# A change to a kernel

A Trainium2 kernel in Tile for eight cores. Each change is traced through the code before it is run; then its result is given, and at the end why.

## The inputs

From the reference program:

~~~python
kernel_name = 'mk_recurrent_d1_jaxref_r8_216fce'
_drawn_inputs = setup_float32
def setup_float32(seed: int=0):
    np.random.seed(seed)
    _w = jnp.asarray
    def _L0_attn_setup():
        import jax, jax.numpy as jnp
        import numpy as np
        B, T, C, H = (2, 256, 256, 16)
        HD = C // H
        BASE = 10000.0
        def _rope_tables(seq_len, d):
            p = jnp.arange(d // 2, dtype=jnp.float32)
            theta = jnp.power(BASE, -2.0 ** p / d)
            pos = jnp.arange(1, seq_len + 1, dtype=jnp.float32)[:, None]
            c = pos * theta
            ang = jnp.concatenate([c, c], axis=-1)
            return (jnp.cos(ang), jnp.sin(ang))
        def _rope(x):
            d = x.shape[-1]
            cos, sin = _rope_tables(x.shape[-2], d)
            half = d // 2
            x_rot = jnp.concatenate([-x[..., half:], x[..., :half]], axis=-1)
            return x * cos + x_rot * sin
        key = jax.random.key(0)
        k1, k2, k3 = jax.random.split(key, 3)
        x = jax.random.normal(k1, (B, T, C), dtype=jnp.float32)
        Wqkv = jax.random.normal(k2, (3 * C, C), dtype=jnp.float32) * 0.02
        bqkv = jnp.zeros((3 * C,), dtype=jnp.float32)
        Wo = jax.random.normal(k3, (C, C), dtype=jnp.float32) * 0.02
        bo = jnp.zeros((C,), dtype=jnp.float32)
        return {'x': x, 'Wqkv': Wqkv, 'bqkv': bqkv, 'Wo': Wo, 'bo': bo}
    _L0_attn_in = _L0_attn_setup()
    def _L0_ffn_setup():
        import math
        import jax, jax.numpy as jnp
        import numpy as np
        DIM = 256
        RANK = 8
        B, T = (4, 512)
        def _orthogonal(key, n):
            a = jax.random.normal(key, (n, n), dtype=jnp.float32)
            q, r = jnp.linalg.qr(a)
            q = q * jnp.sign(jnp.diagonal(r))[None, :]
            return q
        key = jax.random.key(0)
        kx, kf = jax.random.split(key)
        x = jax.random.normal(kx, (B, T, DIM), dtype=jnp.float32)
        fkeys = jax.random.split(kf, RANK)
        factors = jnp.stack([_orthogonal(fkeys[r], DIM) * (r + 1) ** (-0.5) for r in range(RANK)])
        bias = jnp.zeros((DIM,), dtype=jnp.float32)
        return {'x': x, 'factors': factors, 'bias': bias}
    _L0_ffn_in = _L0_ffn_setup()
    _d = {'L0_attn_x': _L0_attn_in['x'], 'L0_attn_Wqkv': _L0_attn_in['Wqkv'], 'L0_attn_bqkv': _L0_attn_in['bqkv'], 'L0_attn_Wo': _L0_attn_in['Wo'], 'L0_attn_bo': _L0_attn_in['bo'], 'L0_ffn_factors': _L0_ffn_in['factors'], 'L0_ffn_bias': _L0_ffn_in['bias']}
    _x0 = _d['L0_attn_x']
    _d['L0_attn_x'] = jax.random.normal(jax.random.fold_in(jax.random.key(0), 1), (4, 512, 256), dtype=_x0.dtype)
    del _x0
    return _d
def setup_float32(seed=0):
    import zlib
    import numpy as np
    out = dict(_drawn_inputs(seed))
    spreads = {'L0_attn_bqkv': (0.0, 0.754), 'L0_attn_bo': (0.0, 0.397), 'L0_ffn_bias': (0.0, 0.8)}
    factors = {'L0_attn_Wqkv': 8.0, 'L0_attn_Wo': 4.974}
    for name, (base, spread) in spreads.items():
        noise = np.random.default_rng([zlib.crc32(name.encode()), seed]).standard_normal(out[name].shape)
        drawn = base * np.exp(spread * noise) if base else spread * noise
        out[name] = jnp.asarray(drawn.astype(out[name].dtype))
    for name, factor in factors.items():
        out[name] = (out[name] * factor).astype(out[name].dtype)
    return out
def setup_inputs():
    return {k: jnp.asarray(v).astype(jnp.bfloat16) for k, v in setup_float32(0).items()}
~~~

## The kernel

This version passes the check below. Lines that stand in the diff are not repeated here, as marked.

~~~python
import numpy as np
import ml_dtypes
import concourse.bass as bass
from concourse import mybir
from concourse.libnrt import PhysicalAddress, get_dma_mask_from_physical, logical_to_physical_core_id
F32 = mybir.dt.float32
BF = mybir.dt.bfloat16
F16 = mybir.dt.float16
AF = mybir.ActivationFunctionType
OP = mybir.AluOpType
AX = mybir.AxisListType
PSUM = bass.MemoryType.PSUM
POOL = mybir.EngineType.Pool
MROW = 22
def input_shard_spec():
    return {"L0_attn_x": (("core_a", "core_b"), None, None)}
def _consts():
    ident = np.eye(128)
    sel = np.zeros((128, 256))
    for h in range(8):
        base = (h // 4) * 128 + (h % 4) * 32
        for e in range(16):
            sel[h * 16 + e, base + e] = 1.0
        for d in range(8):
            sel[h * 16 + d + 8, base + 16 + d] = -1.0
            sel[h * 16 + d, base + 16 + d + 8] = 1.0
    for j in range(8):
        sel[:, 32 * j + MROW] = 0.0
    dup = np.zeros((128, 128))
    for a in range(128):
        for b in range(128):
            if a // 32 == b // 32 and a % 16 == b % 16 and a % 32 != MROW and b % 32 != MROW:
# ... lines 33 to 39 stand in the diff
    c = (pos * theta).astype(np.float32)
    ang = np.concatenate([c, c], axis=-1).astype(np.float64)
    tab = np.zeros((128, 512))
    for j in range(4):
# ... lines 44 to 57 stand in the diff
    here = int(arm) % 128
    return (PhysicalAddress.from_phys(phys, node_id=arm.node_id_4), get_dma_mask_from_physical(here, phys),
            bin(get_dma_mask_from_physical(phys, here)).count("1"))
def kernel(tc, ins, outs):
    nc = tc.nc
    x = ins["L0_attn_x"]
    wqkv, bqkv = ins["L0_attn_Wqkv"], ins["L0_attn_bqkv"]
# ... lines 65 to 213 stand in the diff
                    nc.tensor.matmul(hps[:, tp], lhs.rearrange("p q o -> p (q o)"), fsum[:, cc], start=(cc == 0), stop=False)
                nc.tensor.matmul(hps[:, tp], ones[:], fbr[:], start=False, stop=True)
            nc.scalar.activation(th[:], hps[:], AF.Tanh, scale=0.5)
# ... lines 217 to 320 stand in the diff
~~~

## The check

Each version is built for the chip and then run in the instruction-level simulator with its race detector on. The run must end, and the outputs must be finite and agree with the reference within bounds. A version can fail by a data race, a semaphore race, a deadlock, NaN or inf, wrong values, a read of memory that it has not written, or a refusal by the build. The simulator fills memory that was never written with NaN and refuses most reads of bytes that still belong to an earlier tile. Tile gives a tile its slot at its first write; tiles of one tag take their slots in the order in which the code first writes them, while other ready work may be reordered; a deadlock over slots is found when the kernel is built.

## Change 1, to the kernel above

~~~diff
--- before.py
+++ after.py
@@ -33,7 +33,9 @@
                 dup[a, b] = 0.25
     q = np.arange(128)
     mask = np.where(q[None, :] > q[:, None], -1.0e30, 0.0)
-    main = np.concatenate([ident, sel, dup, mask], axis=1).astype(ml_dtypes.bfloat16)
+    neg = np.zeros((128, 4))
+    neg[MROW::32, 2:] = -1.0
+    main = np.concatenate([ident, sel, dup, mask, neg], axis=1).astype(ml_dtypes.bfloat16)
     p = np.arange(8, dtype=np.float32)
     theta = np.power(np.float32(10000.0), (-(np.float32(2.0) ** p) / np.float32(16))).astype(np.float32)
     pos = np.arange(1, 513, dtype=np.float32)[:, None]
@@ -44,14 +46,12 @@
         tab[32 * j:32 * j + 16] = np.cos(ang).T
         tab[32 * j + 16:32 * j + 32] = np.sin(ang).T
         tab[32 * j + MROW] = 1.0
-    cv = np.zeros((128, 4), dtype=np.float32)
-    cv[MROW::32, 2:] = -1.0
     perm = np.zeros((2, 128, 128))
     for par in range(2):
         for i in range(64):
             perm[par, 2 * i + par, i] = 1.0
             perm[par, 2 * i + 1 - par, 64 + i] = 1.0
-    return main, tab.astype(np.float16), cv, perm.astype(ml_dtypes.bfloat16)
+    return main, tab.astype(np.float16), perm.astype(ml_dtypes.bfloat16)
 def _peer(arm, r):
     base = arm.logical - arm.logical % 8
     phys = logical_to_physical_core_id(base + r, arm.node_id_4)
@@ -65,149 +65,143 @@
     wo, bo = ins["L0_attn_Wo"], ins["L0_attn_bo"]
     fac, fb = ins["L0_ffn_factors"], ins["L0_ffn_bias"]
     out = outs[0]
-    main_np, tab_np, cv_np, perm_np = _consts()
+    main_np, tab_np, perm_np = _consts()
     main_d = nc.inline_tensor(main_np, name="c_main")
     tab_d = nc.inline_tensor(tab_np, name="c_tab")
-    cv_d = nc.inline_tensor(cv_np, name="c_cv")
     perm_d = nc.inline_tensor(perm_np, name="c_perm")
     hp_g = nc.gpsimd.partition_id() % 2
     hp_t = nc.tensor.partition_id() % 2
     with tc.tile_pool(name="sb", bufs=1) as sb, \
-            tc.tile_pool(name="mm", bufs=3, space=PSUM) as pmm, \
-            tc.tile_pool(name="py", bufs=1, space=PSUM) as py, \
-            tc.tile_pool(name="pms", bufs=1, space=PSUM) as pms:
-        nc.scalar.preload_act_table(AF.Sqrt)
+            tc.tile_pool(name="p1", bufs=2, space=PSUM) as pp1, \
+            tc.tile_pool(name="p2", bufs=3, space=PSUM) as pp2, \
+            tc.tile_pool(name="pym", bufs=1, space=PSUM) as pym:
         xr = sb.tile([128, 4, 256], BF, name="xr")
+        cm = sb.tile([128, 644], BF, name="cm")
+        wr = sb.tile([128, 6, 256], BF, name="wr")
+        bcol = sb.tile([128, 6], BF, name="bcol")
+        tab = sb.tile([128, 512], F16, name="tab")
+        fr = sb.tile([128, 2, 8, 256], BF, name="fr")
+        wor = sb.tile([128, 2, 256], BF, name="wor")
+        fbr = sb.tile([1, 256], BF, name="fbr")
+        bor = sb.tile([1, 256], BF, name="bor")
+        perm = sb.tile([128, 128], BF, name="perm")
+        xq = sb.tile([128, 2, 256], BF, name="xq")
         xv = x.rearrange("one (t p) c -> p (one t) c", p=128)
         nc.sync.dma_start(out=xr[:, 0:2], in_=xv[:, 0:2])
-        cm = sb.tile([128, 640], BF, name="cm")
         nc.scalar.dma_start(out=cm[:], in_=main_d[:, :])
         nc.sync.dma_start(out=xr[:, 2:4], in_=xv[:, 2:4])
-        wr = sb.tile([128, 6, 256], BF, name="wr")
+        nc.scalar.dma_start(out=bcol[:], in_=bqkv.rearrange("(r p) -> p r", p=128), allow_slow_non_contiguous=True)
         nc.sync.dma_start(out=wr[:], in_=wqkv.rearrange("(r p) c -> p r c", p=128))
-        cv = sb.tile([128, 4], F32, name="cv")
-        nc.scalar.dma_start(out=cv[:], in_=cv_d[:, :])
-        bcol = sb.tile([128, 6], BF, name="bcol")
-        nc.scalar.dma_start(out=bcol[:], in_=bqkv.rearrange("(r p) -> p r", p=128), allow_slow_non_contiguous=True)
-        tab = sb.tile([128, 512], F16, name="tab")
-        nc.sync.dma_start(out=tab[:], in_=tab_d[:, :])
-        fr = sb.tile([128, 2, 8, 256], BF, name="fr")
-        for cc in range(2):
-            nc.sync.dma_start(out=fr[:, cc], in_=fac.rearrange("r (cc p) e -> cc p r e", p=128)[cc])
-        wor = sb.tile([128, 2, 256], BF, name="wor")
+        nc.scalar.dma_start(out=tab[:], in_=tab_d[:, :])
+        fv = fac.rearrange("r (cc p) e -> p cc r e", p=128)
+        for k in range(2):
+            for cc in range(2):
+                nc.sync.dma_start(out=fr[:, cc, 4 * k:4 * k + 4], in_=fv[:, cc, 4 * k:4 * k + 4])
         nc.sync.dma_start(out=wor[:], in_=wo.rearrange("(r p) c -> p r c", p=128))
-        fbr = sb.tile([1, 256], BF, name="fbr")
-        nc.scalar.dma_start(out=fbr[:], in_=fb[:].unsqueeze(0))
-        bor = sb.tile([1, 256], BF, name="bor")
-        nc.scalar.dma_start(out=bor[:], in_=bo[:].unsqueeze(0))
+        nc.gpsimd.dma_start(out=perm[:], in_=perm_d[bass.ds(hp_g, 1), :, :].rearrange("o p c -> p (o c)"))
+        for t2 in range(2):
+            nc.gpsimd.dma_start(
+                out=xq[64 * t2:64 * t2 + 64],
+                in_=x.rearrange("one (tp t2 q hh) c -> t2 q (one tp) hh c", tp=2, t2=2, hh=2)[t2][:, :, bass.ds(hp_g, 1), :].rearrange("q a o c -> q a (o c)"))
+        nc.gpsimd.dma_start(out=fbr[:], in_=fb[:].unsqueeze(0))
+        nc.gpsimd.dma_start(out=bor[:], in_=bo[:].unsqueeze(0))
         ident = cm[:, 0:128]
         sel = cm[:, 128:384]
         dup = cm[:, 384:512]
         mask = cm[:, 512:640]
+        neg = cm[:, 640:644]
+        ones = sb.tile([1, 128], BF, name="ones")
+        half = sb.tile([1, 128], BF, name="half")
+        mxp = [[sb.tile([128, 128], BF, name=f"mxp{t}{g}") for g in range(2)] for t in range(4)]
+        vt = sb.tile([128, 4, 8, 17], BF, name="vt")
+        maskw = sb.tile([128, 512], BF, name="maskw")
         eps = sb.tile([128, 1], F32, name="eps")
-        nc.vector.memset(eps[:], 1e-5)
-        ones = sb.tile([1, 128], BF, name="ones")
-        nc.gpsimd.memset(ones[:], 1.0)
-        half = sb.tile([1, 128], BF, name="half")
-        nc.gpsimd.memset(half[:], 0.5)
-        mxp = [[sb.tile([128, 128], BF, name=f"mxp{t}{g}") for g in range(2)] for t in range(4)]
-        for t in range(4):
+        gat = {1: sb.tile([128, 8, 256], BF, name="gat1"), 3: sb.tile([128, 8, 256], BF, name="gat3"), 0: sb.tile([128, 8, 256], BF, name="gat0")}
+        yr = {1: sb.tile([128, 64], BF, name="yr1"), 3: sb.tile([128, 128], BF, name="yr3"), 0: sb.tile([128, 64], BF, name="yr0")}
+        yt = {1: sb.tile([128, 2, 64], BF, name="yt1"), 3: sb.tile([128, 2, 128], BF, name="yt3"), 0: sb.tile([128, 2, 64], BF, name="yt0")}
+        nc.gpsimd.memset(maskw[:, 0:384], 0.0)
+        nc.gpsimd.tensor_copy(maskw[:, 384:512], mask)
+        nc.gpsimd.memset(vt[:, :, :, 16:17], 1.0)
+        for t in (1, 2, 3, 0):
             for g in range(2):
                 nc.gpsimd.memset(mxp[t][g][:], 0.0)
-        vt = sb.tile([128, 4, 8, 17], BF, name="vt")
-        nc.gpsimd.memset(vt[:, :, :, 16:17], 1.0)
-        gat = [sb.tile([128, 8, 256], BF, name=f"gat{t}") for t in range(4)]
-        for t in range(4):
-            nc.gpsimd.memset(gat[t][:], 0.0)
-        yr = [sb.tile([128, 64], BF, name=f"yr{t}") for t in range(4)]
-        perm = sb.tile([128, 128], BF, name="perm")
-        nc.gpsimd.dma_start(out=perm[:], in_=perm_d[bass.ds(hp_g, 1), :, :].rearrange("o p c -> p (o c)"))
-        xq = sb.tile([128, 2, 256], BF, name="xq")
-        for t2 in range(2):
-            nc.gpsimd.dma_start(
-                out=xq[64 * t2:64 * t2 + 64],
-                in_=x.rearrange("one (tp t2 q hh) c -> t2 q (one tp) hh c", tp=2, t2=2, hh=2)[t2][:, :, bass.ds(hp_g, 1), :].rearrange("q a o c -> q a (o c)"))
+        nc.gpsimd.memset(ones[:], 1.0)
+        nc.gpsimd.memset(half[:], 0.5)
+        for k in (1, 3, 0):
+            nc.gpsimd.memset(gat[k][:].bitcast(F32), 0.0)
         def wrow(s, cc):
             return wr[:, bass.ds(hp_t + 2 * s, 1), cc * 128:(cc + 1) * 128].rearrange("p o c -> p (o c)")
         wqk = sb.tile([128, 2, 2, 256], BF, name="wqk")
-        ps = pmm.tile([128, 2, 512], F32, tag="mm", name="ps")
-        for which in range(2):
-            for cc in range(2):
-                nc.tensor.matmul(ps[:, which, cc * 256:(cc + 1) * 256], wrow(which, cc), sel, start=True, stop=True)
-        nc.scalar.copy(wqk[:, 0].rearrange("p a b -> p (a b)"), ps[:, 0])
-        nc.vector.tensor_copy(wqk[:, 1].rearrange("p a b -> p (a b)"), ps[:, 1])
         wv = sb.tile([128, 2, 128], BF, name="wv")
         wot = sb.tile([128, 2, 256], BF, name="wot")
-        ps = pms.tile([128, 2, 128], BF, tag="ms", name="ps")
-        for cc in range(2):
-            nc.tensor.transpose(ps[:, cc], wrow(2, cc), ident)
-        nc.scalar.copy(wv[:], ps[:])
-        bps = pms.tile([128, 4], F32, tag="ms", name="bps")
-        for s in range(2):
-            for g in range(2):
-                nc.tensor.matmul(bps[:, 2 * s + g:2 * s + g + 1], sel[:, g * 128:(g + 1) * 128],
-                                 bcol[:, bass.ds(hp_t + 2 * s, 1)], start=True, stop=True)
         bpos = sb.tile([128, 4], F32, name="bpos")
-        nc.vector.tensor_tensor(bpos[:], bps[:], cv[:], OP.add)
         xn = sb.tile([128, 4, 256], BF, name="xn")
         st = sb.tile([128, 4, 6], F32, name="st")
         mv = sb.tile([128, 4, 2], F32, name="mv")
         rs = sb.tile([128, 4], F32, name="rs")
         xnt = sb.tile([128, 2, 512], BF, name="xnt")
-        for hf in range(2):
+        qs = sb.tile([128, 2, 512], BF, name="qs")
+        ks = sb.tile([128, 2, 512], BF, name="ks")
+        qd = sb.tile([128, 2, 512], BF, name="qd")
+        fsum = sb.tile([128, 2, 256], BF, name="fsum")
+        th = sb.tile([128, 2, 256], F32, name="th")
+        hh = sb.tile([128, 2, 256], F32, name="hh")
+        g2t = sb.tile([128, 2, 256], F32, name="g2t")
+        xg = sb.tile([128, 2, 256], F32, name="xg")
+        cb = sb.tile([128, 256], F32, name="cb")
+        junk = sb.tile([128, 512], BF, name="junk")
+        ym = pym.tile([128, 512], F32, name="ym")
+        fps = ym[:].rearrange("p (a b) -> p a b", a=2)
+        qp2 = ym[:, 136:392]
+        def stat(t):
+            nc.vector.bn_stats(st[:, t], xr[:, t])
+        def aggr(t):
+            nc.vector.bn_aggr(mv[:, t], st[:, t])
+        def rstd(hf):
             hs = slice(2 * hf, 2 * hf + 2)
-            for t in (2 * hf, 2 * hf + 1):
-                nc.vector.bn_stats(st[:, t], xr[:, t])
-                nc.vector.bn_aggr(mv[:, t], st[:, t])
             nc.scalar.activation(rs[:, hs], mv[:, hs, 1], AF.Sqrt, bias=eps[:])
             nc.vector.reciprocal(rs[:, hs], rs[:, hs])
-            for t in (2 * hf, 2 * hf + 1):
-                nc.vector.tensor_scalar(xn[:, t], xr[:, t], mv[:, t, 0:1], rs[:, t:t + 1], OP.subtract, OP.mult)
-            xp = pmm.tile([128, 2, 256], BF, tag="mm", name="xp")
+        def norm(t):
+            nc.vector.tensor_scalar(xn[:, t], xr[:, t], mv[:, t, 0:1], rs[:, t:t + 1], OP.subtract, OP.mult)
+        def xtr(hf):
+            xp = pp2.tile([128, 2, 256], BF, tag="s2", name="xp")
             for t in range(2):
                 for cc in range(2):
                     nc.tensor.transpose(xp[:, cc, t * 128:(t + 1) * 128], xn[:, 2 * hf + t, cc * 128:(cc + 1) * 128], ident)
             nc.scalar.copy(xnt[:, :, 256 * hf:256 * hf + 256], xp[:])
-        nc.scalar.preload_act_table(AF.Exp)
-        qs = sb.tile([128, 2, 512], BF, name="qs")
-        ks = sb.tile([128, 2, 512], BF, name="ks")
-        qd = sb.tile([128, 2, 512], BF, name="qd")
-        for hf in range(2):
+        def proj(s, hf):
             c = slice(256 * hf, 256 * hf + 256)
-            for s, dst in ((0, qs), (1, ks)):
-                pp = pmm.tile([128, 2, 512], F32, tag="mm", name="pp")
-                for g in range(2):
-                    for cc in range(2):
-                        nc.tensor.matmul(pp[:, g, 0:256], wqk[:, s, cc, g * 128:(g + 1) * 128], xnt[:, cc, c],
-                                         start=(cc == 0), stop=(cc == 1))
-                    nc.vector.scalar_tensor_tensor(dst[:, g, c], pp[:, g, 0:256], bpos[:, 2 * s + g:2 * s + g + 1], tab[:, c], OP.add, OP.mult)
-            qdp = pms.tile([128, 2, 256], F32, tag="ms", name="qdp")
+            pj = pp1.tile([128, 2, 512], F32, tag="s1", name="pj")
+            for g in range(2):
+                for cc in range(2):
+                    nc.tensor.matmul(pj[:, g, 0:256], wqk[:, s, cc, g * 128:(g + 1) * 128], xnt[:, cc, c],
+                                     start=(cc == 0), stop=(cc == 1))
+            return pj
+        def rope(s, hf, pj):
+            c = slice(256 * hf, 256 * hf + 256)
+            dst = (qs, ks)[s]
+            for g in range(2):
+                nc.vector.scalar_tensor_tensor(dst[:, g, c], pj[:, g, 0:256], bpos[:, 2 * s + g:2 * s + g + 1], tab[:, c], OP.add, OP.mult)
+        def double(hf):
+            c = slice(256 * hf, 256 * hf + 256)
+            qdp = pp2.tile([128, 2, 256], F32, tag="s2", name="qdp")
             for g in range(2):
                 nc.tensor.matmul(qdp[:, g], dup, qs[:, g, c], start=True, stop=True)
             nc.scalar.copy(qd[:, :, c], qdp[:])
-            vps = pms.tile([128, 2, 128], F32, tag="ms", name="vps")
+        def vproj(hf):
+            vps = pp2.tile([128, 2, 128], F32, tag="s2", name="vps")
             for kl in range(2):
                 kb = 2 * hf + kl
                 for cc in range(2):
                     nc.tensor.matmul(vps[:, kl], xnt[:, cc, kb * 128:(kb + 1) * 128], wv[:, cc], start=(cc == 0), stop=(cc == 1))
             nc.scalar.copy(vt[:, 2 * hf:2 * hf + 2, :, 0:16], vps[:].rearrange("p k (h d) -> p k h d", h=8))
-        g2t = sb.tile([128, 2, 256], F32, name="g2t")
-        xg = sb.tile([128, 2, 256], F32, name="xg")
-        def gate():
-            fsum = sb.tile([128, 2, 256], BF, name="fsum")
-            fps = pmm.tile([128, 2, 256], F32, tag="mm", name="fps")
-            for r in range(8):
-                nc.tensor.matmul(fps[:], ident, fr[:, :, r, :], start=(r == 0), stop=(r == 7))
-            nc.scalar.mul(fsum[:], fps[:], float(1.0 / np.sqrt(8.0)))
-            wps = pms.tile([128, 2, 256], BF, tag="ms", name="wps")
-            for cc in range(2):
-                for rb in range(2):
-                    w = wor[:, rb].rearrange("p (k c) -> p k c", k=2)[:, bass.ds(hp_t if cc == 0 else 1 - hp_t, 1), :]
-                    nc.tensor.transpose(wps[:, cc, rb * 128:(rb + 1) * 128], w.rearrange("p o c -> p (o c)"), ident)
-            nc.scalar.mul(wot[:], wps[:], 0.5)
-            th = sb.tile([128, 2, 256], F32, name="th")
-            hh = sb.tile([128, 2, 256], F32, name="hh")
-            hps = pms.tile([128, 2, 256], F32, tag="ms", name="hps")
+        def fadd(r0, r1):
+            for r in range(r0, r1):
+                nc.tensor.matmul(fps, ident, fr[:, :, r, :], start=(r == 0), stop=(r == 7))
+            if r1 == 8:
+                nc.scalar.mul(fsum[:], fps, float(1.0 / np.sqrt(8.0)))
+        def gate1():
+            hps = pp2.tile([128, 2, 256], F32, tag="s2", name="hps")
             for tp in range(2):
                 for cc in range(2):
                     lhs = xnt[:, cc].rearrange("p (tp q hh) -> p tp q hh", tp=2, hh=2)[:, tp, :, bass.ds(hp_t, 1)]
@@ -217,104 +211,229 @@
             nc.scalar.copy(hh[:], hps[:])
             nc.gpsimd.tensor_tensor(th[:], th[:], hh[:], OP.mult)
             nc.gpsimd.tensor_tensor(g2t[:], th[:], hh[:], OP.add)
-            cps = pms.tile([128, 256], F32, tag="ms", name="cps")
+        def wotr():
+            wps = pp2.tile([128, 2, 256], BF, tag="s2", name="wps")
+            for cc in range(2):
+                for rb in range(2):
+                    w = wor[:, rb].rearrange("p (k c) -> p k c", k=2)[:, bass.ds(hp_t if cc == 0 else 1 - hp_t, 1), :]
+                    nc.tensor.transpose(wps[:, cc, rb * 128:(rb + 1) * 128], w.rearrange("p o c -> p (o c)"), ident)
+            nc.scalar.mul(wot[:], wps[:], 0.5)
+        def gate2():
+            cps = pp2.tile([128, 256], F32, tag="s2", name="cps")
             for cc in range(2):
                 nc.tensor.matmul(cps[:], bcol[:, bass.ds(4 + hp_t if cc == 0 else 5 - hp_t, 1)].to_broadcast([128, 128]), wot[:, cc], start=(cc == 0), stop=False)
             nc.tensor.matmul(cps[:], half[:], bor[:], start=False, stop=True)
-            cb = sb.tile([128, 256], F32, name="cb")
             nc.scalar.copy(cb[:], cps[:])
             nc.gpsimd.tensor_tensor(xg[:], g2t[:], cb[:].unsqueeze(1).to_broadcast([128, 2, 256]), OP.mult)
             nc.gpsimd.tensor_tensor(xg[:], xg[:], xq[:], OP.add)
-        qd2 = {}
-        pts = {}
-        yps = {}
-        def rowmax(t, g):
+        units = [(1, (0, 1)), (2, (0,)), (2, (1,)), (3, (0,)), (3, (1,)), (0, (0, 1))]
+        n = len(units)
+        s1t, s2t, qd2, pts = {}, {}, {}, {}
+        def S1(i, p):
+            t, gs = units[i]
             nk = 128 * (t + 1)
-            s1 = [pmm.tile([128, 2, 512], F32, tag="mm", name="s1") for _ in range(2)]
-            for j in range(4):
-                r = slice(32 * j, 32 * j + 32)
-                nc.tensor.matmul(s1[j // 2][:, j % 2, 0:nk], qd[r, g, 128 * t:128 * t + 128], ks[r, g, 0:nk], start=True, stop=True)
-            for j in range(4):
-                nc.tensor.matmul(s1[j // 2][:, j % 2, nk - 128:nk], ident, mask, start=False, stop=True, skip_group_check=True)
-            for jp in range(2):
-                mo = mxp[t][g][:].rearrange("p (j e) -> p j e", e=32)[:, 2 * jp:2 * jp + 2, MROW]
-                nc.vector.tensor_reduce(mo, s1[jp][:, :, 0:nk], AX.X, OP.max)
-        def qmax(t, g):
-            qp2 = pms.tile([128, 128], F32, tag="ms", name="qp2")
-            nc.tensor.matmul(qp2[:], dup, qs[:, g, 128 * t:128 * t + 128], start=True, stop=False)
-            nc.tensor.matmul(qp2[:], mxp[t][g][:], ident, start=False, stop=True)
-            qd2[t, g] = sb.tile([128, 128], BF, name=f"qd2{t}{g}")
-            nc.scalar.copy(qd2[t, g][:], qp2[:])
-        def probs(t, g):
+            ps = pp1.tile([128, 2, 512], F32, tag="s1", name="s1")
+            for gi, g in enumerate(gs):
+                for j in (2 * p, 2 * p + 1):
+                    r = slice(32 * j, 32 * j + 32)
+                    s1t[i, g, j] = ps[:, j % 2, gi * nk:gi * nk + nk]
+                    nc.tensor.matmul(s1t[i, g, j], qd[r, g, 128 * t:128 * t + 128], ks[r, g, 0:nk],
+                                     start=True, stop=True)
+        def red(i, p):
+            t, gs = units[i]
             nk = 128 * (t + 1)
-            s2 = [pmm.tile([128, 2, 512], F32, tag="mm", name="s2") for _ in range(2)]
-            for kb in range(t + 1):
-                for j in range(4):
-                    r = slice(32 * j, 32 * j + 32)
-                    nc.tensor.matmul(s2[j // 2][:, j % 2, kb * 128:kb * 128 + 128], ks[r, g, kb * 128:(kb + 1) * 128],
-                                     qd2[t, g][r, :], start=True, stop=True)
-            for j in range(4):
-                nc.tensor.matmul(s2[j // 2][:, j % 2, nk - 128:nk], mask, ident, start=False, stop=True, skip_group_check=True)
-            pt = sb.tile([128, 4, 512], BF, name=f"pt{t}{g}")
-            for jp in range(2):
-                nc.scalar.activation(pt[:, 2 * jp:2 * jp + 2, 0:nk], s2[jp][:, :, 0:nk], AF.Exp)
-            pts[t, g] = pt
-        def pv(t, g):
-            if g == 0:
-                yps[t] = py.tile([128, 8, 17], F32, tag="y", name="yps")
-            for j in range(4):
+            for j in (2 * p, 2 * p + 1):
+                for g in gs:
+                    nc.vector.tensor_tensor_reduce(junk[:, 0:nk], s1t[i, g, j], maskw[:, 512 - nk:512], 1.0, -3.0e38, OP.add, OP.max,
+                                                   mxp[t][g][:, 32 * j + MROW:32 * j + MROW + 1])
+        def qmax(i):
+            t, gs = units[i]
+            ng = len(gs)
+            for gi, g in enumerate(gs):
+                o_ = qp2[:, gi * 128:gi * 128 + 128]
+                nc.tensor.matmul(o_, dup, qs[:, g, 128 * t:128 * t + 128], start=True, stop=False)
+                nc.tensor.matmul(o_, mxp[t][g][:], ident, start=False, stop=True)
+            qd2[i] = sb.tile([128, ng, 128], BF, name=f"qd2{i}")
+            nc.scalar.copy(qd2[i][:].rearrange("p g q -> p (g q)"), qp2[:, 0:128 * ng])
+            pts[i] = sb.tile([128, 4, ng, 128 * (t + 1)], BF, name=f"pt{i}")
+        def S2(i, js):
+            t, gs = units[i]
+            nk = 128 * (t + 1)
+            for j in js:
+                s2t[i, j] = pp2.tile([128, 512], F32, tag="s2", name="s2")
+            for gi, g in enumerate(gs):
                 for kb in range(t + 1):
-                    nc.tensor.matmul(yps[t][:, 4 * g + j, :], pts[t, g][:, j, kb * 128:(kb + 1) * 128], vt[:, kb, 4 * g + j, :],
-                                     start=(kb == 0), stop=(kb == t))
-        yts = {}
-        def fin1(t, cc_):
+                    for j in js:
+                        r = slice(32 * j, 32 * j + 32)
+                        c0 = gi * nk + 128 * kb
+                        nc.tensor.matmul(s2t[i, j][:, c0:c0 + 128], ks[r, g, kb * 128:(kb + 1) * 128], qd2[i][r, gi, :],
+                                         start=(gi == 0 and kb == 0), stop=True, skip_group_check=True)
+            for j in js:
+                for gi in range(len(gs)):
+                    c0 = gi * nk + 128 * t
+                    nc.tensor.matmul(s2t[i, j][:, c0:c0 + 128], mask, ident, start=False, stop=True, skip_group_check=True)
+        def expo(i, j):
+            t, gs = units[i]
+            w = 128 * (t + 1) * len(gs)
+            nc.scalar.activation(pts[i][:, j].rearrange("p g k -> p (g k)"), s2t[i, j][:, 0:w], AF.Exp)
+        yv = ym[:, 0:136].rearrange("p (h d) -> p h d", h=8)
+        def pv(i, j):
+            t, gs = units[i]
+            for gi, g in enumerate(gs):
+                for kb in range(t + 1):
+                    nc.tensor.matmul(yv[:, 4 * g + j, :], pts[i][:, j, gi, kb * 128:(kb + 1) * 128], vt[:, kb, 4 * g + j, :],
+                                     start=(kb == 0), stop=(kb == t), skip_group_check=True)
+        grp = {1: (1,), 2: (2, 3), 3: (2, 3), 0: (0,)}
+        ybs = {}
+        def fin1a(t):
             rl = sb.tile([128, 8], F32, name=f"rl{t}")
-            nc.vector.reciprocal(rl[:], yps[t][:, :, 16])
-            yb = sb.tile([128, 8, 16], BF, name=f"yb{t}")
-            nc.vector.tensor_tensor(yb[:], yps[t][:, :, 0:16], rl[:].unsqueeze(2).to_broadcast([128, 8, 16]), OP.mult)
-            ytp = pms.tile([128, 128], F32, tag="ms", name="ytp")
-            nc.tensor.matmul(ytp[:], yb[:].rearrange("p h d -> p (h d)"), perm[:], start=True, stop=True)
-            yt = yts[t] = sb.tile([128, 128], BF, name=f"yt{t}")
-            nc.scalar.copy(yt[:], ytp[:])
+            nc.vector.reciprocal(rl[:], yv[:, :, 16])
+            yb = ybs[t] = sb.tile([128, 8, 16], BF, name=f"yb{t}")
+            nc.vector.tensor_tensor(yb[:], yv[:, :, 0:16], rl[:].unsqueeze(2).to_broadcast([128, 8, 16]), OP.mult)
+        def fin1b(t):
+            ytp = pp2.tile([128, 2, 64], F32, tag="s2", name="ytp")
+            nc.tensor.matmul(ytp[:].rearrange("p a b -> p (a b)"), ybs[t][:].rearrange("p h d -> p (h d)"), perm[:], start=True, stop=True)
+            k = grp[t][-1]
+            c0 = 64 * grp[t].index(t)
+            nc.scalar.copy(yt[k][:, :, c0:c0 + 64], ytp[:])
+        def exch(k, cc_):
             for arm in tc.SwitchCoreId([POOL], n=128):
                 me = arm.logical % 8
                 to, dmask, n_in = _peer(arm, me ^ 1)
-                cc_.remote_dma(yr[t][:], yt[:, 64:128], remote_sem=cc_.sems[t], pid=to.pnc, routing_id=to.rid, dma_engine_mask=dmask)
-                cc_.wait_inc(cc_.sems[t], n_in, acquire=[yr[t][:]])
-        def fin2(t, cc_):
-            tp, t2 = t // 2, t % 2
-            pr = slice(64 * t2, 64 * t2 + 64)
-            sps = pms.tile([128, 256], F32, tag="ms", name="sps")
-            nc.tensor.matmul(sps[pr], yts[t][:, 0:64], wot[:, 0], start=True, stop=False)
-            nc.tensor.matmul(sps[pr], yr[t][:], wot[:, 1], start=False, stop=True)
-            tmp = sb.tile([128, 256], F32, name=f"tmp{t}")
-            nc.vector.tensor_tensor(tmp[pr], sps[pr], g2t[pr, tp], OP.mult)
-            nc.vector.tensor_tensor(gat[t][pr, 0, :], tmp[pr], xg[pr, tp], OP.add)
+                cc_.remote_dma(yr[k][:], yt[k][:, 1, :], remote_sem=cc_.sems[k], pid=to.pnc, routing_id=to.rid, dma_engine_mask=dmask)
+                cc_.wait_inc(cc_.sems[k], n_in, acquire=[yr[k][:]])
+        spss, tmps = {}, {}
+        def rows(k):
+            return slice(0, 128) if k == 3 else slice(64, 128) if k == 1 else slice(0, 64)
+        def fin2a(k):
+            pr = rows(k)
+            sps = spss[k] = pp2.tile([128, 256], F32, tag="s2", name="sps")
+            nc.tensor.matmul(sps[pr], yt[k][:, 0, :], wot[:, 0], start=True, stop=False)
+            nc.tensor.matmul(sps[pr], yr[k][:], wot[:, 1], start=False, stop=True)
+        def fin2b(k):
+            pr, tp = rows(k), k // 2
+            tmp = sb.tile([128, 256], F32, name=f"tmp{k}")
+            nc.vector.tensor_tensor(tmp[pr], spss[k][pr], g2t[pr, tp], OP.mult)
+            (nc.vector if k == 0 else nc.gpsimd).tensor_tensor(gat[k][pr, 0, :], tmp[pr], xg[pr, tp], OP.add)
+        def gather(k, cc_):
+            pr = rows(k)
             for arm in tc.SwitchCoreId([POOL], n=128):
                 me = arm.logical % 8
                 to, dmask, _ = _peer(arm, 0)
                 if me == 0:
-                    cc_.wait_inc(cc_.sems[4 + t], sum(_peer(arm, r)[2] for r in range(1, 8)), acquire=[gat[t][:]])
+                    cc_.wait_inc(cc_.sems[4 + k], sum(_peer(arm, r)[2] for r in range(1, 8)), acquire=[gat[k][:]])
                 else:
-                    cc_.remote_dma(gat[t][pr, me, :], gat[t][pr, 0, :], remote_sem=cc_.sems[4 + t], pid=to.pnc, routing_id=to.rid,
+                    cc_.remote_dma(gat[k][pr, me, :], gat[k][pr, 0, :], remote_sem=cc_.sems[4 + k], pid=to.pnc, routing_id=to.rid,
                                    dma_engine_mask=dmask)
-            nc.sync.dma_start(out=out.rearrange("b (t q hh) c -> t q b hh c", t=4, hh=2)[t],
-                              in_=gat[t][pr].rearrange("p (b hh) c -> p b hh c", hh=2))
-        units = [(t, g) for t in range(4) for g in range(2)]
-        with tc.collective(replica_groups=[list(range(8))], shared_outs=[gt[:] for gt in gat] + [yy[:] for yy in yr], sems=8) as cc_:
-            gate()
-            rowmax(*units[0])
-            for i, u in enumerate(units):
-                qmax(*u)
-                if i + 1 < len(units):
-                    rowmax(*units[i + 1])
-                probs(*u)
+            ov = out.rearrange("b (t q hh) c -> t q b hh c", t=4, hh=2)
+            for i_, t in enumerate(grp[k]):
+                q = slice(64 * (t % 2), 64 * (t % 2) + 64)
+                nc.sync.dma_start(out=ov[t], in_=gat[k][q].rearrange("p (b hh) c -> p b hh c", hh=2))
+        ENG = mybir.EngineType
+        with tc.collective(replica_groups=[list(range(8))], shared_outs=[gt[:] for gt in gat.values()] + [yy[:] for yy in yr.values()], sems=8) as cc_, \
+                tc.manual_schedule(engines={ENG.PE, ENG.Activation, ENG.DVE}):
+            nc.scalar.preload_act_table(AF.Sqrt)
+            nc.vector.memset(eps[:], 1e-5)
+            stat(0)
+            stat(1)
+            aggr(0)
+            aggr(1)
+            rstd_h0 = rstd
+            nc.scalar.activation(rs[:, 0:2], mv[:, 0:2, 1], AF.Sqrt, bias=eps[:])
+            stat(2)
+            nc.vector.reciprocal(rs[:, 0:2], rs[:, 0:2])
+            norm(0)
+            norm(1)
+            xtr(0)
+            stat(3)
+            aggr(2)
+            aggr(3)
+            nc.scalar.activation(rs[:, 2:4], mv[:, 2:4, 1], AF.Sqrt, bias=eps[:])
+            nc.scalar.preload_act_table(AF.Exp)
+            pw = pp1.tile([128, 2, 512], F32, tag="s1", name="pw")
+            for s in range(2):
+                for cc in range(2):
+                    nc.tensor.matmul(pw[:, s, cc * 256:(cc + 1) * 256], wrow(s, cc), sel, start=True, stop=True)
+            bps = pp2.tile([128, 4], F32, tag="s2", name="bps")
+            for s in range(2):
+                for g in range(2):
+                    nc.tensor.matmul(bps[:, 2 * s + g:2 * s + g + 1], sel[:, g * 128:(g + 1) * 128],
+                                     bcol[:, bass.ds(hp_t + 2 * s, 1)], start=True, stop=True)
+            nc.vector.reciprocal(rs[:, 2:4], rs[:, 2:4])
+            norm(2)
+            norm(3)
+            nc.scalar.copy(wqk[:, 0].rearrange("p a b -> p (a b)"), pw[:, 0])
+            nc.vector.tensor_copy(wqk[:, 1].rearrange("p a b -> p (a b)"), pw[:, 1])
+            nc.vector.tensor_tensor(bpos[:], bps[:], neg, OP.add)
+            pvw = pp2.tile([128, 2, 128], BF, tag="s2", name="pvw")
+            for cc in range(2):
+                nc.tensor.transpose(pvw[:, cc], wrow(2, cc), ident)
+            nc.scalar.copy(wv[:], pvw[:])
+            xtr(1)
+            pj = proj(0, 0)
+            rope(0, 0, pj)
+            pj = proj(1, 0)
+            rope(1, 0, pj)
+            vproj(0)
+            double(0)
+            fadd(0, 4)
+            S1(0, 0)
+            red(0, 0)
+            S1(0, 1)
+            red(0, 1)
+            pj = proj(0, 1)
+            rope(0, 1, pj)
+            S1(1, 0)
+            red(1, 0)
+            pj = proj(1, 1)
+            rope(1, 1, pj)
+            double(1)
+            vproj(1)
+            fadd(4, 8)
+            ends = {0: 1, 2: 2, 4: 3, 5: 0}
+            for i in range(n):
+                qmax(i)
                 if i > 0:
-                    pv(*units[i - 1])
-                    if units[i - 1][1] == 1:
-                        fin1(units[i - 1][0], cc_)
-                    elif units[i - 1][0] > 0:
-                        fin2(units[i - 1][0] - 1, cc_)
-            pv(*units[-1])
-            fin1(3, cc_)
-            fin2(3, cc_)
+                    expo(i - 1, 3)
+                if 0 < i < n - 1:
+                    S1(i + 1, 1)
+                    red(i + 1, 1)
+                S2(i, [0, 1, 2])
+                expo(i, 0)
+                expo(i, 1)
+                if i > 0:
+                    pv(i - 1, 3)
+                    if i - 1 in ends:
+                        fin1a(ends[i - 1])
+                S2(i, [3])
+                if i + 2 < n:
+                    S1(i + 2, 0)
+                    red(i + 2, 0)
+                for j in range(3):
+                    pv(i, j)
+                expo(i, 2)
+                if i == 0:
+                    wotr()
+                    gate1()
+                if i == 1:
+                    gate2()
+                if i - 1 in ends:
+                    fin1b(ends[i - 1])
+                    if ends[i - 1] in gat:
+                        exch(ends[i - 1], cc_)
+                if i - 2 in ends and ends[i - 2] in gat:
+                    k = ends[i - 2]
+                    fin2a(k)
+                    fin2b(k)
+                    gather(k, cc_)
+            expo(n - 1, 3)
+            pv(n - 1, 3)
+            fin1a(0)
+            fin1b(0)
+            exch(0, cc_)
+            fin2a(3)
+            fin2b(3)
+            gather(3, cc_)
+            fin2a(0)
+            fin2b(0)
+            gather(0, cc_)
~~~

### Trace

1. The diff, in order.
   - `_consts`: `cv` goes. `neg` (bf16, 4 columns) is appended to `main`, so `cm` becomes [128, 644].
   - Pools: PSUM is now `p1` (2 slots of two banks), `p2` (3 slots of one bank) and `pym` (1 bank).
   - Loads are reordered, `fr` comes in four pieces, and `bcol` and `tab` move to the scalar queue.
   - `gat`, `yr`, `yt` become dicts over 1, 3, 0. `maskw` and `junk` are new.
   - `ym` is one bank shared by `fps`, `qp2` and `yv`.
   - The row maximum uses `tensor_tensor_reduce`. Attention runs over six `units`.
   - Exchange and gather use `sems[k]` and `sems[4 + k]`.
   - The body is issued in written order under `manual_schedule` for PE, Activation and DVE.

2. PSUM space. `p1` takes 2 × 2 = 4 banks, `p2` takes 3, and `pym` takes 1. The sum is 8 banks, which is exactly what the Trainium skill's PSUM page gives per partition. Space closes.

3. `neg`. The old `cv[MROW::32, 2:] = -1.0` becomes the same values in bf16, where -1 is exact. `neg = cm[:, 640:644]` is filled by the `c_main` load. `bpos` adds PSUM `bps` to SBUF `neg`, one PSUM input, so the operand is legal. Row 22 of `ks` becomes (0 − 1) × 1 = −1 through `tab`, as before.

4. Does sharing `ym` break an accumulation? `fps` opens at `fadd(0, 4)` and ends at `fadd(4, 8)`. Between them PE writes only `pj`, `s1`, `qdp` and `vps`, all in other tiles. `qmax` starts in columns 136 to 391 clear the bank's bits but not its data. Each `pv` group runs from kb = 0 to kb = t without another start between, so no open group loses its bits. Accesses by two engines to this one tile are serialized by bank. No loss here.

5. `S2` bits. Only `start=(gi == 0 and kb == 0)` clears. For unit 0, t = 1 and nk = 256: columns 0–127 start, then 128–255, 256–383 and 384–511 find clear bits and overwrite. The mask matmul then adds on columns 128–255 and 384–511. Each head j has an `s2` tile of its own, so row tiles do not meet in one tile. The arithmetic is right.

6. Slots of `s2`. At iteration i, `expo(i - 1, 3)` precedes `S2(i, [0, 1, 2])`, so three slots can come free. `S2(i, [3])` follows `expo(i, 0)`, which releases one. `hps`, `wps`, `cps`, `ytp` and `sps` are each drained by an ACT or DVE instruction written before the slot is needed again. No cycle appears.

7. Preamble, first half. `xtr(0)` fills `xnt[:, :, 0:256]`. `proj(0, 0)`/`rope(0, 0)` write `qs[:, :, 0:256]`, `proj(1, 0)`/`rope(1, 0)` write `ks[:, :, 0:256]`, and `double(0)` writes `qd[:, :, 0:256]`. `S1(0, 0)` and `S1(0, 1)` have t = 1 and nk = 256: they read `qd` columns 128–255 and `ks` columns 0–255. All are written earlier.

8. Preamble, second half. The written order is `pj = proj(0, 1)`, `rope(0, 1, pj)`, `S1(1, 0)`, `red(1, 0)`, `pj = proj(1, 1)`, `rope(1, 1, pj)`, `double(1)`. `units[1]` is `(2, (0,))`, so t = 2, g = 0, nk = 384. The matmul is `qd[r, g, 128 * t:128 * t + 128]` against `ks[r, g, 0:nk]`, that is `qd` columns 256–383 and `ks` columns 0–383. Who has written those?

9. `qd` columns 256–511 are written only by `double(1)`, through `c = slice(256 * hf, 256 * hf + 256)`. `ks` columns 256–511 are written only by `rope(1, 1, pj)`, since `dst = (qs, ks)[s]` takes s = 1. The one half-1 rope that precedes is `rope(0, 1)`, which fills `qs`. Both `qd` and `ks` are `sb` tiles without a memset. Dependencies follow the written order, so the later writers are made to wait for this read, not the read for them. PE order is also held by `manual_schedule`. The stationary operand is therefore 128 columns never written, on every core and every run.

10. What would follow if the read went through: NaN fill in `qd` makes every element of `s1t[1, 0, 0]` and `s1t[1, 0, 1]` NaN. `red(1, 0)` would then read that. The unwritten read is the first event and the NaN its consequence.

11. Are all `S1` halves issued? Before the loop come (0,0), (0,1) and (1,0). In the loop, i = 0 issues `S1(2, 0)` only, because `if 0 < i < n - 1` bars `S1(1, 1)`. At i = 1 comes `S1(2, 1)` and `S1(3, 0)`; at i = 4, `S1(5, 1)`. So `S1(1, 1)` is never issued, and `mxp[2][0]` columns for j = 2 and 3 keep the memset zero. Softmax does not depend on the shift unless the exponentials overflow or flush, so this second slip may be harmless and comes later.

12. Exchange and gather. `exch(1)` falls at i = 1, `fin2a(1)` at i = 2, `exch(3)` at i = 5, and `exch(0)`, `fin2a(3)`, `fin2a(0)` in the tail. Semaphores 1, 3, 0 and 5, 7, 4 lie within eight and are each used by one transfer kind. For k = 3, t = 2 takes columns 0–63 and t = 3 takes 64–127, matching the rows in `gather`. Nothing contrary is found.

13. `yv` reuse. At i = 1, `pv(0, 3)` and `fin1a(1)` precede `pv(1, j)`. At i = 3, `pv(2, 3)` and `fin1a(2)` precede `pv(3, j)`. The order holds.

14. Weighing. Step 9 is certain on every schedule and comes before the loop; step 11 is later and may be harmless. The forecast is a failure at `S1(1, 0)`, which reads `qd` columns 256–383 and `ks` columns 256–383 before `double(1)` and `rope(1, 1, pj)` write them. Its sign may be a NaN on the way, but the unwritten read is met first.

Verdict before the run: it reads memory that it has not written, or goes out of bounds (chance of passing: 4 in 100).

### Result

The version read memory that it had not written, or went out of bounds.

~~~text
concourse.bass_interp.WorkerFailure: Worker process crashed during simulation: 1 (exit code 1), 2 (exit code 1), 3 (exit code 1), 4 (exit code 1), 5 (exit code 1), 6 (exit code 1), 7 (exit code 1), 8 (exit code 1)
Worker 1 raised RuntimeError: Attempt to read data for sbuf tensor qd_186 (id: 50) accessed memory that's uninitialized
(The other workers' errors are in this exception's `raised`, and on stderr.)
~~~

## Trying a fix

Steps 8 and 9 found this fault: worker 1's message names `qd_186` as uninitialized, which is `qd` at `S1(1, 0)`, ahead of `double(1)`. The repair moves that call and its `red` below both writers. Step 11's missing `S1(1, 1)` is mended too, through the loop bound.

~~~diff
--- before.py
+++ after.py
@@ -384,9 +384,9 @@
             pj = proj(0, 1)
             rope(0, 1, pj)
-            S1(1, 0)
-            red(1, 0)
             pj = proj(1, 1)
             rope(1, 1, pj)
             double(1)
+            S1(1, 0)
+            red(1, 0)
             vproj(1)
             fadd(4, 8)
@@ -396,5 +396,5 @@
                 if i > 0:
                     expo(i - 1, 3)
-                if 0 < i < n - 1:
+                if i < n - 1:
                     S1(i + 1, 1)
                     red(i + 1, 1)
~~~

`rope(1, 1, pj)` and `double(1)` now precede the read, so `ks` and `qd` are filled. The loop issues second halves for units 1 to 5, each before its `qmax`. Each `s1` tile is still drained by DVE before the second next one is written, so two slots suffice. PSUM space is unchanged. The remaining risk is a hidden fault in the new row maximum or in the exchanges, and the crash came before the exchanges; passing is likely. Chance of passing: 82 in 100.

The patched version read memory that it had not written, or went out of bounds.

~~~text
concourse.bass_interp.WorkerFailure: Worker process crashed during simulation: 1 (exit code 1), 2 (exit code 1), 3 (exit code 1), 4 (exit code 1), 5 (exit code 1), 6 (exit code 1), 7 (exit code 1), 8 (exit code 1)
Worker 1 raised RuntimeError: Attempt to read data for sbuf tensor pt0_334 (id: 59) accessed memory that's uninitialized
(The other workers' errors are in this exception's `raised`, and on stderr.)
~~~

### A second try, on top of the first

The run shows the first fault gone: `qd_186` is no longer named, and a second fault that it hid now shows. Worker 1 reports `pt0_334`, which is `pts[0]`, the tile named `pt{i}` at i = 0. Its head j is written only by `expo(0, j)`. At i = 0 the loop writes `expo(i, 0)` and `expo(i, 1)`, then `for j in range(3): pv(i, j)`, and only afterwards `expo(i, 2)`. So `pv(0, 2)` reads `pts[0][:, 2]` unwritten, and the later activation is made to wait for the read. Every unit repeats the slip. Head 3 is in order, since `expo(i - 1, 3)` precedes `pv(i - 1, 3)`. The repair has to put `expo(i, 2)` above the `pv` loop; that keeps the three-head loop whole.

~~~diff
--- before.py
+++ after.py
@@ -410,7 +410,7 @@
                     S1(i + 2, 0)
                     red(i + 2, 0)
+                expo(i, 2)
                 for j in range(3):
                     pv(i, j)
-                expo(i, 2)
                 if i == 0:
                     wotr()
~~~

Heads 0, 1 and 2 of each `pts[i]` are now written before their `pv`. No other Activation instruction stood between `expo(i, 1)` and `expo(i, 2)`, so that engine's order is unchanged. The `s2` slot of head 2 is freed no later in the written order, so no slot cycle arises, and space is unchanged. Normalization, both exchanges and the gathers have not been reached by a run; a fault there could still appear, but their reads all follow their writes. Chance of passing: 83 in 100.

The patched version passed the check.

The run confirms that the version patched by both tries passes the check; it was not run on a chip. The patch cures both unwritten reads: `S1(1, 0)` now stands below `rope(1, 1, pj)` and `double(1)`, and `expo(i, 2)` above `pv(i, 2)`. The loop-bound hunk was never tested alone, so its need is not proven. The last forecast says "both exchanges", but three are written: `exch(1)`, `exch(3)` and `exch(0)`.

## Why change 1 failed

The check refuses most reads of SBUF that was never written, these matmuls' reads included, and a dependency, which follows the written order, makes a later writer wait for an earlier reader. The old kernel ran both projection half-loops before any `rowmax`, and each `probs` before its `pv`.

A chip would be harmed too (not run): row maxima taken from whatever bytes lay there can overflow or flush the exponentials.

The trace in hindsight. The forecast was right, and by the true cause. Steps 8 and 9 decided it. The result settles step 14's doubt in favour of the unwritten read over NaN.

Step 1 is false in "`bcol` and `tab` move to the scalar queue": `bcol` was already on `nc.scalar`; of the two only `tab` changed queue.

The trace missed `pv(i, 2)` preceding `expo(i, 2)`; step 13 checked `yv` reuse but not who writes `pts`. The run after the first try showed that second fault.

Step 11's unissued `S1(1, 1)` is real in the code; the patched version does not have it, since `if i < n - 1` issues it at i = 0. No run showed whether it would have failed the check.

To carry over. When a kernel is rewritten into a hand-ordered software pipeline, take each early-issued stage, compute the exact column range it reads, and find the writer of those columns above it in the code. Do the same for each loop over heads that consumes what per-head calls produce.
